# A change to a kernel

A Trainium2 kernel in raw Bass. Each change is traced through the code before it is run; then its result is given, and at the end why.

## The inputs

From the reference program:

~~~python
kernel_name = 'mk_cond_resid_d2_seqx_r4_108ae1'
~~~

The reference program's inputs, by name, type and shape:

~~~text
x: float32 [8, 256, 1024]
condB_coeff: float32 [8]
itok_B_6_15: int32 [8]
mask_Bx4096x4096_ik1: int32 [8, 1024, 1024]
L0_cond_W: float32 [1024, 1024]
L0_cond_b: float32 [1024]
L1_cond_base_weight: float32 [1024, 1024]
L1_cond_base_bias: float32 [1024]
L1_cond_lora_A_w: float32 [32, 16, 1024]
L1_cond_lora_B_w: float32 [32, 1024, 16]
~~~

## The kernel

This version passes the check below.

~~~python
from contextlib import ExitStack
import concourse.bass as bass
from concourse import mybir
F32 = mybir.dt.float32
F32R = mybir.dt.float32r
I32 = mybir.dt.int32
ALU = mybir.AluOpType
ACT = mybir.ActivationFunctionType
AX_X = mybir.AxisListType.X
P = 128
Q = 32
HALF = 512
def two_layer_kernel(nc, x, coeff, ids, mask, W0, b0, W1, b1, lora_a, lora_b, out):
    NB, S, D = x.shape
    NL, R, _ = lora_a.shape
    KT = D // P
    ST = S // P
    OH = D // HALF
    KG = D // HALF
    TG = HALF // P
    SLOTS = 5
    WS = 4
    UB = 3
    assert (NB, S, D, R) == (8, 256, 1024, 16) and NB * R == P
    last = NB - 1
    pieces = [("x", 0)] + [("w0", 0, p) for p in range(4)]
    for j in range(4):
        pieces += [("m", j), ("w0", 1, j)]
    pieces += [("x", 1)]
    for j in range(4):
        pieces += [("m", 4 + j), ("w1", 0, j)]
    pieces += [("a",), ("b",), ("b1",)] + [("w1", 1, p) for p in range(4)]
    LEAD = len(pieces)
    batch_pieces = [("x", 0), ("x", 1)] + [("m", k) for k in range(KT)]
    PER = len(batch_pieces)
    assert PER % SLOTS == 0
    WEIGHT = {"x": 64, "m": 16, "w0": 16, "w1": 16, "a": 16 * NB, "b": 16 * NB, "b1": 16}
    place, filled = {}, [0] * SLOTS
    for n, piece in enumerate(pieces):
        filled[n % SLOTS] += WEIGHT[piece[0]]
        place[piece] = (n % SLOTS, filled[n % SLOTS])
    def slot_of(j):
        return (LEAD + j) % SLOTS
    gain = [sum(WEIGHT[batch_pieces[j][0]] for j in range(PER) if slot_of(j) == s) for s in range(SLOTS)]
    def landed_at(b, piece):
        if isinstance(b, int) and b == 0:
            return place[piece]
        j = batch_pieces.index(piece)
        s = slot_of(j)
        upto = sum(WEIGHT[batch_pieces[i][0]] for i in range(j + 1) if slot_of(i) == s)
        return s, (b - 1) * gain[s] + filled[s] + upto
    units = []
    for p in range(4):
        units += [("w0", 0, p, h) for h in range(2)]
    for j in range(4):
        units += [("w0", 1, j, h) for h in range(2)]
    for j in range(4):
        units += [("w1", 0, j, h) for h in range(2)]
    units += [("a", 0), ("a", 1), ("b", 0), ("b", 1)]
    for p in range(4):
        units += [("w1", 1, p, h) for h in range(2)]
    number = {u: n for n, u in enumerate(units)}
    W0_UNITS = sum(u[0] == "w0" for u in units)
    scratch_a = nc.dram_tensor("adapter_a_parts", [NB, P, KT * 2 * R], F32).ap()
    scratch_b = nc.dram_tensor("adapter_b_parts", [2, P, D], F32).ap()
    with ExitStack() as ctx:
        def sb(name, shape, dt=F32):
            return ctx.enter_context(nc.sbuf_tensor(name, shape, dt))
        def sem(name):
            return ctx.enter_context(nc.semaphore(name))
        load = sb("load", [P, SLOTS, D])
        w0t = sb("w0t", [P, KT, D])
        w1hi = sb("w1hi", [P, KT, D], F32R)
        w1lo = sb("w1lo", [P, KT, D], F32R)
        whi = sb("whi", [P, WS, D], F32R)
        wlo = sb("wlo", [P, WS, D], F32R)
        xt = sb("xt", [P, TG, S])
        xhi = sb("xhi", [P, KT, S], F32R)
        xlo = sb("xlo", [P, KT, S], F32R)
        xy = sb("xy", [P, 2, ST, D])
        yhi = sb("yhi", [P, ST, KT, P], F32R)
        ylo = sb("ylo", [P, ST, KT, P], F32R)
        bias0 = sb("bias0", [P, D])
        bias1lo = sb("bias1lo", [P, D], F32R)
        cs = sb("cs", [P, NB])
        id_row = sb("id_row", [1, NB], I32)
        ident = sb("ident", [P, P])
        at = sb("at", [P, 2, KT, 2 * R], F32R)
        bt = sb("bt", [P, 2, D], F32R)
        hsum = sb("hsum", [P, ST, R])
        ht = sb("ht", [P, S], F32R)
        a_stage = yhi[:, :, :, :].rearrange("p s k m -> p (s k m)").rearrange("p (b k r) -> p b k r", b=NB, k=KT)
        b_stage = ylo[:, :, :, :].rearrange("p s k m -> p (s k m)").rearrange("p (h o) -> p h o", h=2)
        b_sorted_view = xt[:, :, :].rearrange("p t m -> p (t m)")
        ps = ctx.enter_context(nc.psum_tensor("ps", [P, 8, HALF], F32))
        ACC, ZB, TR, SM = 0, 4, 6, 7
        UNIT_BANKS = (ZB, ZB + 1, TR)
        HT0 = 128
        landed = [sem(f"landed{s}") for s in range(SLOTS)]
        ids_in = sem("ids_in")
        coeff_in = sem("coeff_in")
        bias0_in = sem("bias0_in")
        x_in = sem("x_in")
        parts_stored = sem("parts_stored")
        bias1_moved = sem("bias1_moved")
        at_in = sem("at_in")
        bt_in = sem("bt_in")
        z_stored = sem("z_stored")
        ident_set = sem("ident_set")
        zeros_set = sem("zeros_set")
        ones_set = sem("ones_set")
        xb_added = sem("xb_added")
        unit_turned = sem("unit_turned")
        w0_copied = sem("w0_copied")
        parts_hi = sem("parts_hi")
        parts_lo = sem("parts_lo")
        b_sorted = sem("b_sorted")
        bias1_hi = sem("bias1_hi")
        bias1_lo = sem("bias1_lo")
        x_turned = sem("x_turned")
        x_hi = sem("x_hi")
        x_lo = sem("x_lo")
        sign_made = sem("sign_made")
        w_made = sem("w_made")
        w_hi = sem("w_hi")
        w_lo = sem("w_lo")
        w_used = sem("w_used")
        acc_done = sem("acc_done")
        y_made = sem("y_made")
        y_turned = sem("y_turned")
        y_hi = sem("y_hi")
        y_lo = sem("y_lo")
        h_done = sem("h_done")
        h_summed = sem("h_summed")
        h_turned = sem("h_turned")
        h_hi = sem("h_hi")
        h_lo = sem("h_lo")
        z_done = sem("z_done")
        z_made = sem("z_made")
        block = ctx.enter_context(nc.Block())
        def arrived(eng, b, piece):
            s, v = landed_at(b, piece)
            eng.wait_ge(landed[s], v)
            return s
        def split_count(u):
            return u + 1 - min(u + 1, W0_UNITS)
        def split_views(u, part):
            kind = units[u][0]
            bank = ps[:, UNIT_BANKS[u % UB], :]
            if kind == "w1":
                _, g, p, h = units[u]
                k0 = g * TG + 2 * h
                w = (w1hi, w1lo)[part]
                return w[:, k0:k0 + 2, 2 * P * p:2 * P * (p + 1)], bank.rearrange("p (k o) -> p k o", k=2)
            h = units[u][1]
            if kind == "a":
                dst = a_stage[:, :, 4 * h:4 * h + 4, part * R:(part + 1) * R].rearrange("p b k r -> p k b r")
                return dst, bank.rearrange("p (k b r) -> p k b r", k=4, b=NB)
            dst = b_stage[:, part, :].rearrange("p (m o) -> p o m", o=8)[:, 4 * h:4 * h + 4, :]
            return dst, bank.rearrange("p (o m) -> p o m", o=4)
        @block.sync
        def _(sp):
            names = []
            def start(s, b, piece):
                kind = piece[0]
                if kind == "x":
                    for a in range(4):
                        c0 = piece[1] * HALF + a * P
                        src = x[bass.ds(b, 1), :, c0:c0 + P].rearrange("e (n q) f -> (e q) n f", q=Q)
                        dst = load[a * Q:(a + 1) * Q, s, :].rearrange("q (n f) -> q n f", f=P)
                        sp.dma_start(dst, src).then_inc(landed[s], 16)
                elif kind == "m":
                    g, t = piece[1] // TG, piece[1] % TG
                    src = mask[bass.ds(b, 1)].rearrange("e (g j t) o -> (e g) t j o", g=KG, t=TG)[g, t]
                    sp.dma_start(load[:, s, :].bitcast(I32), src).then_inc(landed[s], 16)
                elif kind in ("w0", "w1"):
                    w = W0 if kind == "w0" else W1
                    _, g, p = piece
                    src = w[2 * P * p:2 * P * (p + 1), g * HALF:(g + 1) * HALF].rearrange("(t q) f -> q t f", q=P)
                    sp.dma_start(load[:, s, :].rearrange("p (t f) -> p t f", t=2), src).then_inc(landed[s], 16)
                elif kind == "a":
                    for e in range(NB):
                        src = lora_a[bass.ds(names[e], 1)].rearrange("e r d -> (e r) d")
                        sp.dma_start(load[e * R:(e + 1) * R, s, :], src).then_inc(landed[s], 16)
                elif kind == "b":
                    for e in range(NB):
                        src = lora_b[bass.ds(names[e], 1)].rearrange("e (p o) r -> (e p) (o r)", p=P)
                        sp.dma_start(load[:, s, e * P:(e + 1) * P], src).then_inc(landed[s], 16)
                else:
                    sp.dma_start(load[96:97, s, :], b1.rearrange("(e o) -> e o", e=1)).then_inc(landed[s], 16)
            def slot_free(b, piece):
                kind = piece[0]
                if kind == "x":
                    sp.wait_ge(x_turned, 2 * b + piece[1] + 1)
                elif kind == "m":
                    sp.wait_ge(w_lo, KT * b + piece[1] + 1)
                elif kind == "b1":
                    sp.wait_ge(bias1_lo, 1)
                elif kind == "b":
                    sp.wait_ge(b_sorted, 1)
                else:
                    sp.wait_ge(unit_turned, number[(*piece, 1)] + 1)
            def start_batch_piece(b, j, first):
                if j >= SLOTS:
                    slot_free(b, batch_pieces[j - SLOTS])
                elif first:
                    slot_free(0, pieces[LEAD + j - SLOTS])
                else:
                    slot_free(b - 1, batch_pieces[PER + j - SLOTS])
                start(slot_of(j), b, batch_pieces[j])
            def load_rows(b, p, wait):
                if wait:
                    sp.wait_ge(z_stored, 64 * (b - 1))
                src = x[bass.ds(b, 1)].rearrange("e (t q) d -> (e q) t d", q=P)
                sp.dma_start(xy[:, p], src).then_inc(x_in, 16)
            def load_adapter(b, p, wait):
                if wait:
                    sp.wait_ge(z_done, 4 * (b - 1))
                src = scratch_a[bass.ds(b, 1)].rearrange("e p f -> (e p) f")
                sp.dma_start(at[:, p].rearrange("p k r -> p (k r)").bitcast(F32), src).then_inc(at_in, 16)
                for row, part in ((0, 0), (32, 0), (64, 1)):
                    src = scratch_b[part, bass.ds(b * R, R), :]
                    sp.dma_start(bt[row:row + R, p, :].bitcast(F32), src).then_inc(bt_in, 16)
            def store_z(b, p, st, oh):
                sp.wait_ge(z_made, 4 * b + 2 * st + oh + 1)
                dst = out[bass.ds(b, 1), st * P:(st + 1) * P, oh * HALF:(oh + 1) * HALF].rearrange("e q o -> (e q) o")
                sp.dma_start(dst, xy[:, p, st, oh * HALF:(oh + 1) * HALF]).then_inc(z_stored, 16)
            def step(b, p, first=False, end=False):
                q = 1 - p
                if not end:
                    for j in range(5):
                        start_batch_piece(b + 1, j, first)
                    start_batch_piece(b + 1, 5, first)
                    start_batch_piece(b + 1, 6, first)
                if not first:
                    store_z(b - 1, q, 1, 0)
                if not end:
                    start_batch_piece(b + 1, 7, first)
                if not first:
                    store_z(b - 1, q, 1, 1)
                if not end:
                    start_batch_piece(b + 1, 8, first)
                    load_rows(b + 1, q, not first)
                    load_adapter(b + 1, q, not first)
                store_z(b, p, 0, 0)
                if not end:
                    start_batch_piece(b + 1, 9, first)
                store_z(b, p, 0, 1)
            sp.dma_start(id_row[:, :], ids.rearrange("(e b) -> e b", e=1)).then_inc(ids_in, 16)
            for n, piece in enumerate(pieces):
                if n >= SLOTS:
                    slot_free(0, pieces[n - SLOTS])
                if n == 5:
                    sp.dma_start(cs[:, :], coeff.rearrange("(e b) -> e b", e=1).to_broadcast([P, NB])).then_inc(coeff_in, 16)
                if piece == ("a",):
                    sp.wait_ge(ids_in, 16)
                    for e in range(NB):
                        names.append(sp.value_load(id_row[0:1, e:e + 1], min_val=0, max_val=NL - 1))
                start(n % SLOTS, 0, piece)
                if piece == ("m", 4):
                    sp.dma_start(bias0[:, :], b0.rearrange("(e o) -> e o", e=1).to_broadcast([P, D])).then_inc(bias0_in, 16)
                    load_rows(0, 0, False)
            sp.wait_ge(parts_lo, split_count(number[("b", 1)]))
            sp.dma_start(scratch_a.rearrange("b p f -> p b f"), a_stage.rearrange("p b k r -> p b (k r)").bitcast(F32)).then_inc(parts_stored, 16)
            sp.dma_start(scratch_b.rearrange("h p o -> p h o"), b_stage.bitcast(F32)).then_inc(parts_stored, 16)
            sp.wait_ge(bias1_lo, 1)
            sp.wait_ge(zeros_set, 1)
            sp.wait_ge(bias1_hi, 2)
            for p in range(2):
                sp.dma_start(bt[97:98, p, :].bitcast(F32), bias1lo[96:97, :].bitcast(F32)).then_inc(bias1_moved, 16)
            sp.wait_ge(parts_stored, 32)
            load_adapter(0, 0, False)
            step(0, 0, first=True)
            with sp.Fori(0, (NB - 2) // 2) as i:
                step(2 * i + 1, 1)
                step(2 * i + 2, 0)
            step(last, 1, end=True)
            store_z(last, 1, 1, 0)
            store_z(last, 1, 1, 1)
            sp.wait_ge(z_stored, 64 * NB)
        @block.gpsimd
        def _(pool):
            nc.gpsimd.memset(ident[:, :], 0.0).then_inc(ident_set, 1)
            pool.wait_ge(ident_set, 1)
            nc.gpsimd.affine_select(out=ident[:, :], in_=ident[:, :], compare_op=ALU.not_equal, fill=1.0, base=0,
                                    pattern=[[-1, P]], channel_multiplier=1).then_inc(ident_set, 1)
            pool.wait_ge(ident_set, 2)
            nc.gpsimd.memset(bt[:, :, :].bitcast(F32), 0.0).then_inc(zeros_set, 1)
            pool.wait_ge(zeros_set, 1)
            nc.gpsimd.memset(ht[:, :].bitcast(F32), 0.0).then_inc(zeros_set, 1)
            pool.wait_ge(zeros_set, 2)
            nc.gpsimd.memset(ht[96:98, :].bitcast(F32), 1.0).then_inc(ones_set, 1)
            pool.wait_ge(ones_set, 1)
            pool.wait_ge(bias0_in, 16)
            def add_bias0(b, p):
                pool.wait_ge(x_in, 16 * (b + 1))
                for st in range(ST):
                    pool.wait_ge(xb_added, 2 * b + st)
                    nc.gpsimd.tensor_tensor(xy[:, p, st, :], xy[:, p, st, :], bias0[:, :], ALU.add).then_inc(xb_added, 1)
            add_bias0(0, 0)
            with pool.Fori(0, (NB - 2) // 2) as i:
                add_bias0(2 * i + 1, 1)
                add_bias0(2 * i + 2, 0)
            add_bias0(last, 1)
        @block.scalar
        def _(act):
            def copy_w0(u):
                _, g, p, h = units[u]
                act.wait_ge(unit_turned, u + 1)
                k0 = g * TG + 2 * h
                nc.scalar.activation(w0t[:, k0:k0 + 2, 2 * P * p:2 * P * (p + 1)],
                                     ps[:, UNIT_BANKS[u % UB], :].rearrange("p (k o) -> p k o", k=2),
                                     ACT.Copy).then_inc(w0_copied, 1)
            def split_hi(u):
                act.wait_ge(unit_turned, u + 1)
                dst, src = split_views(u, 0)
                nc.scalar.activation(dst, src, ACT.Copy).then_inc(parts_hi, 1)
            def sign(b, k):
                s = arrived(act, b, ("m", k))
                nc.scalar.activation(load[:, s, :], load[:, s, :].bitcast(I32), ACT.Copy,
                                     bias=-1.0, scale=2.0).then_inc(sign_made, 1)
            def chunk_hi(b, k, first=False):
                s, _ = landed_at(b, ("m", k))
                act.wait_ge(w_made, KT * b + k + 1)
                if not (first and k < WS):
                    act.wait_ge(w_used, KT * b + k + 1 - WS)
                nc.scalar.activation(whi[:, k % WS, :], load[:, s, :], ACT.Copy).then_inc(w_hi, 1)
            def rows_hi(b, g, first=False):
                act.wait_ge(x_turned, 2 * b + g + 1)
                if not first:
                    act.wait_ge(w_used, KT * b)
                nc.scalar.activation(xhi[:, g * TG:(g + 1) * TG, :], xt[:, :, :], ACT.Copy).then_inc(x_hi, 1)
            def y_parts_hi(b, st, g):
                act.wait_ge(y_turned, 4 * b + 2 * st + g + 1)
                nc.scalar.activation(yhi[:, st, g * TG:(g + 1) * TG, :],
                                     ps[:, TR, :].rearrange("p (k m) -> p k m", k=TG), ACT.Copy).then_inc(y_hi, 1)
            def h_parts_hi(b, st):
                act.wait_ge(h_turned, 2 * b + st + 1)
                for row in (0, 64):
                    nc.scalar.activation(ht[row:row + R, st * P:(st + 1) * P],
                                         ps[0:R, SM, HT0 + st * P:HT0 + (st + 1) * P], ACT.Copy).then_inc(h_hi, 1)
            def step(b, first=False, end=False):
                if not first:
                    sign(b, 7)
                    chunk_hi(b, 4)
                    y_parts_hi(b - 1, 1, 0)
                    chunk_hi(b, 5)
                    y_parts_hi(b - 1, 1, 1)
                    if not end:
                        sign(b + 1, 0)
                    chunk_hi(b, 6)
                    h_parts_hi(b - 1, 1)
                    if not end:
                        sign(b + 1, 1)
                    chunk_hi(b, 7)
                else:
                    sign(b + 1, 0)
                    sign(b + 1, 1)
                if not end:
                    sign(b + 1, 2)
                    rows_hi(b + 1, 0)
                    rows_hi(b + 1, 1)
                    sign(b + 1, 3)
                    chunk_hi(b + 1, 0)
                y_parts_hi(b, 0, 0)
                if not end:
                    sign(b + 1, 4)
                    chunk_hi(b + 1, 1)
                y_parts_hi(b, 0, 1)
                if not end:
                    sign(b + 1, 5)
                h_parts_hi(b, 0)
                if not end:
                    chunk_hi(b + 1, 2)
                    sign(b + 1, 6)
                    chunk_hi(b + 1, 3)
            rows_hi(0, 0, first=True)
            for u in range(8):
                copy_w0(u)
            for j in range(4):
                sign(0, j)
                copy_w0(8 + 2 * j)
                copy_w0(9 + 2 * j)
                chunk_hi(0, j, first=True)
            rows_hi(0, 1, first=True)
            for j in range(4):
                sign(0, 4 + j)
                split_hi(W0_UNITS + 2 * j)
                split_hi(W0_UNITS + 2 * j + 1)
                chunk_hi(0, 4 + j, first=True)
            s = arrived(act, 0, ("b",))
            act.wait_ge(x_lo, 2)
            nc.scalar.activation(b_sorted_view.rearrange("p (o b r) -> p o b r", o=8, b=NB),
                                 load[:, s, :].rearrange("p (b o r) -> p o b r", b=NB, o=8),
                                 ACT.Copy).then_inc(b_sorted, 1)
            for u in range(number[("a", 0)], number[("b", 1)] + 1):
                split_hi(u)
            s = arrived(act, 0, ("b1",))
            act.wait_ge(zeros_set, 1)
            for p in range(2):
                nc.scalar.activation(bt[96:97, p, :], load[96:97, s, :], ACT.Copy).then_inc(bias1_hi, 1)
            for u in range(number[("b", 1)] + 1, len(units)):
                split_hi(u)
            act.wait_ge(parts_stored, 32)
            act.wait_ge(ones_set, 1)
            step(0, first=True)
            with act.Fori(0, (NB - 2) // 2) as i:
                step(2 * i + 1)
                step(2 * i + 2)
            step(last, end=True)
            y_parts_hi(last, 1, 0)
            y_parts_hi(last, 1, 1)
            h_parts_hi(last, 1)
        @block.vector
        def _(dve):
            def split_lo(u):
                dve.wait_ge(parts_hi, split_count(u))
                hi, src = split_views(u, 0)
                lo, _ = split_views(u, 1)
                nc.vector.tensor_tensor(lo, src, hi.bitcast(F32), ALU.subtract).then_inc(parts_lo, 1)
            def turn_rows(b, g):
                s = arrived(dve, b, ("x", g))
                if not (isinstance(b, int) and b == 0 and g == 0):
                    dve.wait_ge(x_lo, 2 * b + g)
                nc.vector.transpose(xt[:, :, :].rearrange("p t (n q) -> p n t q", q=Q),
                                    load[:, s, :].rearrange("p (n i t) -> p n t i", t=TG, i=Q)).then_inc(x_turned, 1)
            def rows_lo(b, g):
                dve.wait_ge(x_hi, 2 * b + g + 1)
                k = slice(g * TG, (g + 1) * TG)
                nc.vector.tensor_tensor(xlo[:, k, :], xt[:, :, :], xhi[:, k, :].bitcast(F32),
                                        ALU.subtract).then_inc(x_lo, 1)
            def make_w(b, k):
                s, _ = landed_at(b, ("m", k))
                dve.wait_ge(sign_made, KT * b + k + 1)
                nc.vector.scalar_tensor_tensor(load[:, s, :], load[:, s, :], cs[:, bass.ds(b, 1)], w0t[:, k, :],
                                               ALU.mult, ALU.add).then_inc(w_made, 1)
            def chunk_lo(b, k):
                s, _ = landed_at(b, ("m", k))
                dve.wait_ge(w_hi, KT * b + k + 1)
                nc.vector.tensor_tensor(wlo[:, k % WS, :], load[:, s, :], whi[:, k % WS, :].bitcast(F32),
                                        ALU.subtract).then_inc(w_lo, 1)
            def make_y(b, p, st, oh):
                dve.wait_ge(xb_added, 2 * b + st + 1)
                if (st, oh) == (ST - 1, OH - 1):
                    dve.wait_ge(w_used, KT * (b + 1))
                else:
                    dve.wait_ge(acc_done, 3 * b + 2 * st + oh + 1)
                rows = xy[:, p, st, oh * HALF:(oh + 1) * HALF]
                nc.vector.tensor_tensor(rows, ps[:, ACC + 2 * st + oh, :], rows, ALU.add).then_inc(y_made, 1)
            def y_parts_lo(b, st, g):
                dve.wait_ge(y_hi, 4 * b + 2 * st + g + 1)
                k = slice(g * TG, (g + 1) * TG)
                nc.vector.tensor_tensor(ylo[:, st, k, :], ps[:, TR, :].rearrange("p (k m) -> p k m", k=TG),
                                        yhi[:, st, k, :].bitcast(F32), ALU.subtract).then_inc(y_lo, 1)
            def sum_h(b, st):
                dve.wait_ge(h_done, 2 * b + st + 1)
                nc.vector.tensor_reduce(hsum[:, st, :],
                                        ps[:, SM, st * 2 * R:(st + 1) * 2 * R].rearrange("p (j r) -> p r j", j=2),
                                        AX_X, ALU.add).then_inc(h_summed, 1)
            def h_parts_lo(b, st):
                dve.wait_ge(h_hi, 2 * (2 * b + st + 1))
                nc.vector.tensor_tensor(ht[32:32 + R, st * P:(st + 1) * P],
                                        ps[0:R, SM, HT0 + st * P:HT0 + (st + 1) * P],
                                        ht[0:R, st * P:(st + 1) * P].bitcast(F32), ALU.subtract).then_inc(h_lo, 1)
            def make_z(b, p, st, oh):
                dve.wait_ge(z_done, 4 * b + 2 * st + oh + 1)
                rows = xy[:, p, st, oh * HALF:(oh + 1) * HALF]
                nc.vector.tensor_tensor(rows, ps[:, ZB + oh, :], rows, ALU.add).then_inc(z_made, 1)
            def step(b, p, first=False, end=False):
                q = 1 - p
                if not first:
                    make_w(b, 7)
                    chunk_lo(b, 4)
                    y_parts_lo(b - 1, 1, 0)
                    chunk_lo(b, 5)
                    y_parts_lo(b - 1, 1, 1)
                    if not end:
                        make_w(b + 1, 0)
                    chunk_lo(b, 6)
                    sum_h(b - 1, 1)
                    h_parts_lo(b - 1, 1)
                    if not end:
                        make_w(b + 1, 1)
                    chunk_lo(b, 7)
                    if not end:
                        make_w(b + 1, 2)
                        turn_rows(b + 1, 0)
                    make_y(b, p, 0, 0)
                    make_y(b, p, 0, 1)
                else:
                    make_w(b + 1, 0)
                    make_w(b + 1, 1)
                    make_w(b + 1, 2)
                    turn_rows(b + 1, 0)
                if not end:
                    rows_lo(b + 1, 0)
                if not first:
                    make_y(b, p, 1, 0)
                    make_y(b, p, 1, 1)
                if not end:
                    turn_rows(b + 1, 1)
                    rows_lo(b + 1, 1)
                    make_w(b + 1, 3)
                    chunk_lo(b + 1, 0)
                if not first:
                    make_z(b - 1, q, 1, 0)
                y_parts_lo(b, 0, 0)
                if not end:
                    make_w(b + 1, 4)
                    chunk_lo(b + 1, 1)
                y_parts_lo(b, 0, 1)
                if not end:
                    make_w(b + 1, 5)
                if not first:
                    make_z(b - 1, q, 1, 1)
                sum_h(b, 0)
                h_parts_lo(b, 0)
                if not end:
                    chunk_lo(b + 1, 2)
                    make_w(b + 1, 6)
                    chunk_lo(b + 1, 3)
                make_z(b, p, 0, 0)
                if end:
                    y_parts_lo(b, 1, 0)
                    y_parts_lo(b, 1, 1)
                make_z(b, p, 0, 1)
            turn_rows(0, 0)
            rows_lo(0, 0)
            dve.wait_ge(coeff_in, 16)
            for j in range(4):
                if j == 0:
                    dve.wait_ge(w0_copied, W0_UNITS // 2)
                make_w(0, j)
                chunk_lo(0, j)
            turn_rows(0, 1)
            rows_lo(0, 1)
            dve.wait_ge(w0_copied, W0_UNITS)
            for j in range(4):
                make_w(0, 4 + j)
                split_lo(W0_UNITS + 2 * j)
                split_lo(W0_UNITS + 2 * j + 1)
                chunk_lo(0, 4 + j)
            for u in range(number[("a", 0)], number[("b", 1)] + 1):
                split_lo(u)
            s, _ = place[("b1",)]
            dve.wait_ge(bias1_hi, 1)
            nc.vector.tensor_tensor(bias1lo[96:97, :], load[96:97, s, :], bt[96:97, 0, :].bitcast(F32),
                                    ALU.subtract).then_inc(bias1_lo, 1)
            for st in range(ST):
                for oh in range(OH):
                    make_y(0, 0, st, oh)
            for u in range(number[("b", 1)] + 1, len(units)):
                split_lo(u)
            step(0, 0, first=True)
            with dve.Fori(0, (NB - 2) // 2) as i:
                step(2 * i + 1, 1)
                step(2 * i + 2, 0)
            step(last, 1, end=True)
            sum_h(last, 1)
            h_parts_lo(last, 1)
            make_z(last, 1, 1, 0)
            make_z(last, 1, 1, 1)
        @block.tensor
        def _(pe):
            def turn_unit(u):
                bank = UNIT_BANKS[u % UB]
                if u >= UB:
                    if u - UB < W0_UNITS:
                        pe.wait_ge(w0_copied, u - UB + 1)
                    else:
                        pe.wait_ge(parts_lo, split_count(u - UB))
                unit = units[u]
                if unit[0] == "b":
                    pe.wait_ge(b_sorted, 1)
                else:
                    s = arrived(pe, 0, unit[:-1])
                if unit[0] in ("w0", "w1"):
                    h = unit[3]
                    raw = load[:, s, :].rearrange("p (t f) -> p t f", t=2)
                    for t in range(2):
                        if unit[0] == "w0":
                            src = raw[:, t, :].rearrange("p (j c) -> p c j", c=TG)
                            cut = [src[:, 2 * h + c] for c in range(2)]
                        else:
                            cut = [raw[:, t, (2 * h + c) * P:(2 * h + c + 1) * P] for c in range(2)]
                        for c in range(2):
                            at0 = c * 2 * P + t * P
                            op = nc.tensor.transpose(ps[:, bank, at0:at0 + P], cut[c], ident[:, :])
                else:
                    h = unit[1]
                    for c in range(4):
                        if unit[0] == "a":
                            src = load[:, s, (4 * h + c) * P:(4 * h + c + 1) * P]
                        else:
                            src = b_sorted_view[:, (4 * h + c) * P:(4 * h + c + 1) * P]
                        op = nc.tensor.transpose(ps[:, bank, c * P:(c + 1) * P], src, ident[:, :])
                op.then_inc(unit_turned, 1)
            def layer1(b, k, first=False):
                if k % TG == 0:
                    pe.wait_ge(x_lo, 2 * b + k // TG + 1)
                if k == 0 and not first:
                    pe.wait_ge(y_made, 4 * b)
                pe.wait_ge(w_lo, KT * b + k + 1)
                s = k % WS
                for st in range(ST):
                    rows = slice(st * P, (st + 1) * P)
                    for n, (xa, wa) in enumerate(((xhi, whi), (xhi, wlo), (xlo, whi))):
                        for oh in range(OH):
                            op = nc.tensor.matmul(ps[:, ACC + 2 * st + oh, :], xa[:, k, rows],
                                                  wa[:, s, oh * HALF:(oh + 1) * HALF],
                                                  start=(k == 0 and n == 0), stop=(k == KT - 1 and n == 2))
                            if k == KT - 1 and n == 2 and (st, oh) != (ST - 1, OH - 1):
                                op.then_inc(acc_done, 1)
                op.then_inc(w_used, 1)
            def turn_y(b, p, st, g):
                pe.wait_ge(y_made, 4 * b + 2 * st + g + 1)
                n = 4 * b + 2 * st + g
                if isinstance(n, int) and n == 0:
                    pe.wait_ge(parts_lo, split_count(len(units) - 1))
                else:
                    pe.wait_ge(y_lo, n)
                for c in range(TG):
                    k = g * TG + c
                    op = nc.tensor.transpose(ps[:, TR, c * P:(c + 1) * P], xy[:, p, st, k * P:(k + 1) * P], ident[:, :])
                op.then_inc(y_turned, 1)
            def adapter_h(b, p, st):
                pe.wait_ge(at_in, 16 * (b + 1))
                pe.wait_ge(y_lo, 4 * b + 2 * st + 2)
                c0 = st * 2 * R
                for k in range(KT):
                    nc.tensor.matmul(ps[:, SM, c0:c0 + 2 * R], yhi[:, st, k, :], at[:, p, k, :],
                                     start=(k == 0), stop=False, skip_group_check=True)
                    op = nc.tensor.matmul(ps[:, SM, c0:c0 + R], ylo[:, st, k, :], at[:, p, k, 0:R],
                                          start=False, stop=(k == KT - 1), skip_group_check=True)
                op.then_inc(h_done, 1)
            def turn_h(b, st):
                pe.wait_ge(h_summed, 2 * b + st + 1)
                nc.tensor.transpose(ps[0:R, SM, HT0 + st * P:HT0 + (st + 1) * P], hsum[:, st, :],
                                    ident[:, :]).then_inc(h_turned, 1)
            def layer2(b, p, st, oh, ks=range(KT), first=False):
                n = 4 * b + 2 * st + oh
                for k in ks:
                    if k == 0:
                        pe.wait_ge(y_lo, 4 * b + 2 * st + 2)
                        if not first:
                            pe.wait_ge(z_made, n - 1)
                    for i, (ya, wa) in enumerate(((yhi, w1hi), (yhi, w1lo), (ylo, w1hi))):
                        nc.tensor.matmul(ps[:, ZB + oh, :], ya[:, st, k, :], wa[:, k, oh * HALF:(oh + 1) * HALF],
                                         start=(k == 0 and i == 0), stop=False)
                if ks[-1] == KT - 1:
                    pe.wait_ge(bt_in, 48 * (b + 1))
                    pe.wait_ge(h_lo, 2 * b + st + 1)
                    nc.tensor.matmul(ps[:, ZB + oh, :], ht[:, st * P:(st + 1) * P], bt[:, p, oh * HALF:(oh + 1) * HALF],
                                     start=False, stop=True).then_inc(z_done, 1)
            def step(b, p, end=False):
                q = 1 - p
                layer1(b, 0)
                layer1(b, 1)
                turn_y(b - 1, q, 1, 0)
                layer1(b, 2)
                turn_y(b - 1, q, 1, 1)
                layer1(b, 3)
                layer1(b, 4)
                adapter_h(b - 1, q, 1)
                layer1(b, 5)
                turn_h(b - 1, 1)
                layer1(b, 6)
                layer1(b, 7)
                layer2(b - 1, q, 1, 0)
                turn_y(b, p, 0, 0)
                layer2(b - 1, q, 1, 1, range(0, 4))
                turn_y(b, p, 0, 1)
                layer2(b - 1, q, 1, 1, range(4, 8))
                adapter_h(b, p, 0)
                layer2(b, p, 0, 0, range(0, 3))
                turn_h(b, 0)
                layer2(b, p, 0, 0, range(3, 8))
                if end:
                    turn_y(b, p, 1, 0)
                    layer2(b, p, 0, 1, range(0, 4))
                    turn_y(b, p, 1, 1)
                    layer2(b, p, 0, 1, range(4, 8))
                else:
                    layer2(b, p, 0, 1)
            pe.wait_ge(ident_set, 2)
            for u in range(8):
                turn_unit(u)
            for k in range(4):
                turn_unit(8 + 2 * k)
                turn_unit(9 + 2 * k)
                layer1(0, k, first=True)
            for k in range(4, 8):
                turn_unit(8 + 2 * k)
                turn_unit(9 + 2 * k)
                layer1(0, k, first=True)
            for u in range(24, len(units)):
                turn_unit(u)
            turn_y(0, 0, 0, 0)
            turn_y(0, 0, 0, 1)
            adapter_h(0, 0, 0)
            pe.wait_ge(parts_lo, split_count(len(units) - 1))
            layer2(0, 0, 0, 0, range(0, 3), first=True)
            turn_h(0, 0)
            pe.wait_ge(bias1_hi, 2)
            pe.wait_ge(bias1_moved, 32)
            layer2(0, 0, 0, 0, range(3, 8), first=True)
            layer2(0, 0, 0, 1, first=True)
            with pe.Fori(0, (NB - 2) // 2) as i:
                step(2 * i + 1, 1)
                step(2 * i + 2, 0)
            step(last, 1, end=True)
            adapter_h(last, 1, 1)
            layer2(last, 1, 1, 0, range(0, 3))
            turn_h(last, 1)
            layer2(last, 1, 1, 0, range(3, 8))
            layer2(last, 1, 1, 1)
_INS = ["x", "condB_coeff", "itok_B_6_15", "mask_Bx4096x4096_ik1", "L0_cond_W", "L0_cond_b",
        "L1_cond_base_weight", "L1_cond_base_bias", "L1_cond_lora_A_w", "L1_cond_lora_B_w"]
_OUTS = [((8, 256, 1024), "float32")]
def kernel(**inputs):
    import numpy as _np
    import concourse.bacc as _bacc
    from concourse import mybir as _mybir
    from concourse.bass_utils import run_bass_kernel_spmd as _run
    nc = _bacc.Bacc("TRN2", target_bir_lowering=False, num_devices=1, dynamic_dma_scratch_size=1024)
    arrays, args = {}, []
    for name in _INS:
        a = _np.ascontiguousarray(inputs[name])
        arrays[f"in_{name}_dram"] = a
        args.append(nc.dram_tensor(f"in_{name}_dram", a.shape, _mybir.dt.from_np(a.dtype), kind="ExternalInput").ap())
    for i, (shape, dtype) in enumerate(_OUTS):
        dt = _mybir.dt.from_np(_np.dtype(dtype))
        args.append(nc.dram_tensor(f"out_{i}_dram", shape, dt, kind="ExternalOutput").ap())
    two_layer_kernel(nc, *args)
    r = _run(nc, [arrays], core_ids=[0])
    got = tuple(r.results[0][f"out_{i}_dram"] for i in range(len(_OUTS)))
    return got[0]
~~~

## The check

Each version is built for the chip and then run in the instruction-level simulator with its race detector on. The run must end, and the outputs must be finite and agree with the reference within bounds. A version can fail by a data race, a semaphore race, a deadlock, NaN or inf, wrong values, a read of memory that it has not written, or a refusal by the build. The simulator fills memory that was never written with NaN and refuses most reads of bytes that still belong to an earlier tile.

## Change 1, to the kernel above

~~~diff
--- before.py
+++ after.py
@@ -20,10 +20,9 @@
     TG = HALF // P
     SLOTS = 5
     WS = 4
-    UB = 3
     assert (NB, S, D, R) == (8, 256, 1024, 16) and NB * R == P
     last = NB - 1
-    pieces = [("x", 0)] + [("w0", 0, p) for p in range(4)]
+    pieces = [("w0", 0, p) for p in range(4)] + [("x", 0)]
     for j in range(4):
         pieces += [("m", j), ("w0", 1, j)]
     pieces += [("x", 1)]
@@ -31,7 +30,8 @@
         pieces += [("m", 4 + j), ("w1", 0, j)]
     pieces += [("a",), ("b",), ("b1",)] + [("w1", 1, p) for p in range(4)]
     LEAD = len(pieces)
-    batch_pieces = [("x", 0), ("x", 1)] + [("m", k) for k in range(KT)]
+    batch_pieces = [("m", 0), ("m", 1), ("x", 0), ("m", 2), ("m", 3),
+                    ("m", 4), ("m", 5), ("x", 1), ("m", 6), ("m", 7)]
     PER = len(batch_pieces)
     assert PER % SLOTS == 0
     WEIGHT = {"x": 64, "m": 16, "w0": 16, "w1": 16, "a": 16 * NB, "b": 16 * NB, "b1": 16}
@@ -94,8 +94,8 @@
         b_sorted_view = xt[:, :, :].rearrange("p t m -> p (t m)")
         ps = ctx.enter_context(nc.psum_tensor("ps", [P, 8, HALF], F32))
         ACC, ZB, TR, SM = 0, 4, 6, 7
-        UNIT_BANKS = (ZB, ZB + 1, TR)
         HT0 = 128
+        unit_bank = [ZB + u % 3 if u <= number[("b", 1)] else ZB + u % 2 for u in range(len(units))]
         landed = [sem(f"landed{s}") for s in range(SLOTS)]
         ids_in = sem("ids_in")
         coeff_in = sem("coeff_in")
@@ -146,7 +146,7 @@
             return u + 1 - min(u + 1, W0_UNITS)
         def split_views(u, part):
             kind = units[u][0]
-            bank = ps[:, UNIT_BANKS[u % UB], :]
+            bank = ps[:, unit_bank[u], :]
             if kind == "w1":
                 _, g, p, h = units[u]
                 k0 = g * TG + 2 * h
@@ -228,23 +228,18 @@
             def step(b, p, first=False, end=False):
                 q = 1 - p
                 if not end:
-                    for j in range(5):
+                    for j in range(9):
                         start_batch_piece(b + 1, j, first)
-                    start_batch_piece(b + 1, 5, first)
-                    start_batch_piece(b + 1, 6, first)
                 if not first:
                     store_z(b - 1, q, 1, 0)
                 if not end:
-                    start_batch_piece(b + 1, 7, first)
+                    start_batch_piece(b + 1, 9, first)
                 if not first:
                     store_z(b - 1, q, 1, 1)
                 if not end:
-                    start_batch_piece(b + 1, 8, first)
                     load_rows(b + 1, q, not first)
                     load_adapter(b + 1, q, not first)
                 store_z(b, p, 0, 0)
-                if not end:
-                    start_batch_piece(b + 1, 9, first)
                 store_z(b, p, 0, 1)
             sp.dma_start(id_row[:, :], ids.rearrange("(e b) -> e b", e=1)).then_inc(ids_in, 16)
             for n, piece in enumerate(pieces):
@@ -309,7 +304,7 @@
                 act.wait_ge(unit_turned, u + 1)
                 k0 = g * TG + 2 * h
                 nc.scalar.activation(w0t[:, k0:k0 + 2, 2 * P * p:2 * P * (p + 1)],
-                                     ps[:, UNIT_BANKS[u % UB], :].rearrange("p (k o) -> p k o", k=2),
+                                     ps[:, unit_bank[u], :].rearrange("p (k o) -> p k o", k=2),
                                      ACT.Copy).then_inc(w0_copied, 1)
             def split_hi(u):
                 act.wait_ge(unit_turned, u + 1)
@@ -340,54 +335,70 @@
                     nc.scalar.activation(ht[row:row + R, st * P:(st + 1) * P],
                                          ps[0:R, SM, HT0 + st * P:HT0 + (st + 1) * P], ACT.Copy).then_inc(h_hi, 1)
             def step(b, first=False, end=False):
-                if not first:
-                    sign(b, 7)
+                if first:
+                    y_parts_hi(b, 0, 0)
+                    y_parts_hi(b, 0, 1)
+                    for u in range(number[("b", 1)] + 1, len(units)):
+                        split_hi(u)
+                    h_parts_hi(b, 0)
+                    rows_hi(b + 1, 0)
+                    for k in range(3):
+                        sign(b + 1, k)
+                        chunk_hi(b + 1, k)
+                        if k == 0:
+                            rows_hi(b + 1, 1)
+                else:
                     chunk_hi(b, 4)
                     y_parts_hi(b - 1, 1, 0)
                     chunk_hi(b, 5)
                     y_parts_hi(b - 1, 1, 1)
+                    chunk_hi(b, 6)
                     if not end:
                         sign(b + 1, 0)
-                    chunk_hi(b, 6)
                     h_parts_hi(b - 1, 1)
+                    chunk_hi(b, 7)
                     if not end:
                         sign(b + 1, 1)
-                    chunk_hi(b, 7)
-                else:
-                    sign(b + 1, 0)
-                    sign(b + 1, 1)
-                if not end:
-                    sign(b + 1, 2)
-                    rows_hi(b + 1, 0)
-                    rows_hi(b + 1, 1)
+                        chunk_hi(b + 1, 0)
+                        sign(b + 1, 2)
+                        chunk_hi(b + 1, 1)
+                        sign(b + 1, 3)
+                        chunk_hi(b + 1, 2)
+                        rows_hi(b + 1, 0)
+                        sign(b + 1, 4)
+                        rows_hi(b + 1, 1)
+                    y_parts_hi(b, 0, 0)
+                    if not end:
+                        chunk_hi(b + 1, 3)
+                    y_parts_hi(b, 0, 1)
+                    if not end:
+                        sign(b + 1, 5)
+                    h_parts_hi(b, 0)
+                if first:
                     sign(b + 1, 3)
-                    chunk_hi(b + 1, 0)
-                y_parts_hi(b, 0, 0)
-                if not end:
+                    chunk_hi(b + 1, 3)
                     sign(b + 1, 4)
-                    chunk_hi(b + 1, 1)
-                y_parts_hi(b, 0, 1)
-                if not end:
                     sign(b + 1, 5)
-                h_parts_hi(b, 0)
-                if not end:
-                    chunk_hi(b + 1, 2)
+                if not end:
                     sign(b + 1, 6)
-                    chunk_hi(b + 1, 3)
-            rows_hi(0, 0, first=True)
+                    sign(b + 1, 7)
             for u in range(8):
                 copy_w0(u)
+            sign(0, 0)
+            rows_hi(0, 0, first=True)
             for j in range(4):
-                sign(0, j)
+                sign(0, j + 1)
+                chunk_hi(0, j, first=True)
                 copy_w0(8 + 2 * j)
                 copy_w0(9 + 2 * j)
-                chunk_hi(0, j, first=True)
-            rows_hi(0, 1, first=True)
+                if j == 3:
+                    rows_hi(0, 1, first=True)
             for j in range(4):
-                sign(0, 4 + j)
+                if j < 3:
+                    sign(0, 5 + j)
+                chunk_hi(0, 4 + j, first=True)
                 split_hi(W0_UNITS + 2 * j)
                 split_hi(W0_UNITS + 2 * j + 1)
-                chunk_hi(0, 4 + j, first=True)
             s = arrived(act, 0, ("b",))
             act.wait_ge(x_lo, 2)
             nc.scalar.activation(b_sorted_view.rearrange("p (o b r) -> p o b r", o=8, b=NB),
@@ -399,8 +410,6 @@
             act.wait_ge(zeros_set, 1)
             for p in range(2):
                 nc.scalar.activation(bt[96:97, p, :], load[96:97, s, :], ACT.Copy).then_inc(bias1_hi, 1)
-            for u in range(number[("b", 1)] + 1, len(units)):
-                split_hi(u)
             act.wait_ge(parts_stored, 32)
             act.wait_ge(ones_set, 1)
             step(0, first=True)
@@ -468,68 +477,85 @@
                 nc.vector.tensor_tensor(rows, ps[:, ZB + oh, :], rows, ALU.add).then_inc(z_made, 1)
             def step(b, p, first=False, end=False):
                 q = 1 - p
-                if not first:
-                    make_w(b, 7)
-                    chunk_lo(b, 4)
-                    y_parts_lo(b - 1, 1, 0)
-                    chunk_lo(b, 5)
-                    y_parts_lo(b - 1, 1, 1)
-                    if not end:
-                        make_w(b + 1, 0)
-                    chunk_lo(b, 6)
-                    sum_h(b - 1, 1)
-                    h_parts_lo(b - 1, 1)
-                    if not end:
-                        make_w(b + 1, 1)
-                    chunk_lo(b, 7)
-                    if not end:
-                        make_w(b + 1, 2)
-                        turn_rows(b + 1, 0)
-                    make_y(b, p, 0, 0)
-                    make_y(b, p, 0, 1)
-                else:
+                if first:
+                    y_parts_lo(b, 0, 0)
+                    y_parts_lo(b, 0, 1)
+                    for u in range(number[("b", 1)] + 1, len(units)):
+                        split_lo(u)
+                    sum_h(b, 0)
+                    h_parts_lo(b, 0)
+                    turn_rows(b + 1, 0)
+                    rows_lo(b + 1, 0)
                     make_w(b + 1, 0)
-                    make_w(b + 1, 1)
-                    make_w(b + 1, 2)
-                    turn_rows(b + 1, 0)
-                if not end:
-                    rows_lo(b + 1, 0)
-                if not first:
-                    make_y(b, p, 1, 0)
-                    make_y(b, p, 1, 1)
-                if not end:
+                    chunk_lo(b + 1, 0)
                     turn_rows(b + 1, 1)
                     rows_lo(b + 1, 1)
+                    make_w(b + 1, 1)
+                    chunk_lo(b + 1, 1)
+                    make_w(b + 1, 2)
+                    chunk_lo(b + 1, 2)
+                    make_z(b, p, 0, 0)
                     make_w(b + 1, 3)
+                    chunk_lo(b + 1, 3)
+                    make_z(b, p, 0, 1)
+                    for k in range(4, 8):
+                        make_w(b + 1, k)
+                    return
+                chunk_lo(b, 4)
+                y_parts_lo(b - 1, 1, 0)
+                chunk_lo(b, 5)
+                y_parts_lo(b - 1, 1, 1)
+                if not end:
+                    turn_rows(b + 1, 0)
+                chunk_lo(b, 6)
+                if not end:
+                    make_w(b + 1, 0)
+                sum_h(b - 1, 1)
+                chunk_lo(b, 7)
+                h_parts_lo(b - 1, 1)
+                if not end:
                     chunk_lo(b + 1, 0)
-                if not first:
-                    make_z(b - 1, q, 1, 0)
+                    make_w(b + 1, 1)
+                    chunk_lo(b + 1, 1)
+                    make_w(b + 1, 2)
+                    chunk_lo(b + 1, 2)
+                make_y(b, p, 0, 0)
+                make_y(b, p, 0, 1)
+                if not end:
+                    rows_lo(b + 1, 0)
+                make_y(b, p, 1, 0)
+                make_y(b, p, 1, 1)
+                if not end:
+                    turn_rows(b + 1, 1)
+                    make_w(b + 1, 3)
+                make_z(b - 1, q, 1, 0)
+                if not end:
+                    rows_lo(b + 1, 1)
                 y_parts_lo(b, 0, 0)
                 if not end:
+                    chunk_lo(b + 1, 3)
+                y_parts_lo(b, 0, 1)
+                if not end:
                     make_w(b + 1, 4)
-                    chunk_lo(b + 1, 1)
-                y_parts_lo(b, 0, 1)
+                make_z(b - 1, q, 1, 1)
+                sum_h(b, 0)
                 if not end:
                     make_w(b + 1, 5)
-                if not first:
-                    make_z(b - 1, q, 1, 1)
-                sum_h(b, 0)
                 h_parts_lo(b, 0)
                 if not end:
-                    chunk_lo(b + 1, 2)
                     make_w(b + 1, 6)
-                    chunk_lo(b + 1, 3)
                 make_z(b, p, 0, 0)
-                if end:
+                if not end:
+                    make_w(b + 1, 7)
+                else:
                     y_parts_lo(b, 1, 0)
                     y_parts_lo(b, 1, 1)
                 make_z(b, p, 0, 1)
             turn_rows(0, 0)
             rows_lo(0, 0)
             dve.wait_ge(coeff_in, 16)
+            dve.wait_ge(w0_copied, W0_UNITS // 2)
             for j in range(4):
-                if j == 0:
-                    dve.wait_ge(w0_copied, W0_UNITS // 2)
                 make_w(0, j)
                 chunk_lo(0, j)
             turn_rows(0, 1)
@@ -537,9 +563,9 @@
             dve.wait_ge(w0_copied, W0_UNITS)
             for j in range(4):
                 make_w(0, 4 + j)
+                chunk_lo(0, 4 + j)
                 split_lo(W0_UNITS + 2 * j)
                 split_lo(W0_UNITS + 2 * j + 1)
-                chunk_lo(0, 4 + j)
             for u in range(number[("a", 0)], number[("b", 1)] + 1):
                 split_lo(u)
             s, _ = place[("b1",)]
@@ -549,8 +575,6 @@
             for st in range(ST):
                 for oh in range(OH):
                     make_y(0, 0, st, oh)
-            for u in range(number[("b", 1)] + 1, len(units)):
-                split_lo(u)
             step(0, 0, first=True)
             with dve.Fori(0, (NB - 2) // 2) as i:
                 step(2 * i + 1, 1)
@@ -563,12 +587,13 @@
         @block.tensor
         def _(pe):
             def turn_unit(u):
-                bank = UNIT_BANKS[u % UB]
-                if u >= UB:
-                    if u - UB < W0_UNITS:
-                        pe.wait_ge(w0_copied, u - UB + 1)
+                bank = unit_bank[u]
+                before = [v for v in range(u) if unit_bank[v] == bank]
+                if before:
+                    if before[-1] < W0_UNITS:
+                        pe.wait_ge(w0_copied, before[-1] + 1)
                     else:
-                        pe.wait_ge(parts_lo, split_count(u - UB))
+                        pe.wait_ge(parts_lo, split_count(before[-1]))
                 unit = units[u]
                 if unit[0] == "b":
                     pe.wait_ge(b_sorted, 1)
@@ -616,7 +641,7 @@
                 pe.wait_ge(y_made, 4 * b + 2 * st + g + 1)
                 n = 4 * b + 2 * st + g
                 if isinstance(n, int) and n == 0:
-                    pe.wait_ge(parts_lo, split_count(len(units) - 1))
+                    pe.wait_ge(parts_lo, split_count(number[("b", 1)]))
                 else:
                     pe.wait_ge(y_lo, n)
                 for c in range(TG):
@@ -685,18 +710,19 @@
             pe.wait_ge(ident_set, 2)
             for u in range(8):
                 turn_unit(u)
-            for k in range(4):
-                turn_unit(8 + 2 * k)
-                turn_unit(9 + 2 * k)
+            for u in (8, 9):
+                turn_unit(u)
+            for k in range(8):
+                if k < 7:
+                    turn_unit(10 + 2 * k)
+                    turn_unit(11 + 2 * k)
                 layer1(0, k, first=True)
-            for k in range(4, 8):
-                turn_unit(8 + 2 * k)
-                turn_unit(9 + 2 * k)
-                layer1(0, k, first=True)
-            for u in range(24, len(units)):
+            for u in range(24, number[("b", 1)] + 1):
                 turn_unit(u)
             turn_y(0, 0, 0, 0)
             turn_y(0, 0, 0, 1)
+            for u in range(number[("b", 1)] + 1, len(units)):
+                turn_unit(u)
             adapter_h(0, 0, 0)
             pe.wait_ge(parts_lo, split_count(len(units) - 1))
             layer2(0, 0, 0, 0, range(0, 3), first=True)
~~~

### Trace

1. The hunks, in order.
 - `UB` goes. `pieces` puts the four W0 pieces before `("x", 0)`. `batch_pieces` becomes m0, m1, x0, m2, m3, m4, m5, x1, m6, m7. These touch the five `load` slots and the `landed` counts.
 - `unit_bank` replaces `UNIT_BANKS`: PSUM banks 4, 5, 6 up to unit 27, then banks 4, 5. `split_views` and `copy_w0` use it.
 - The sync `step` issues j = 0..8 in a row, then j = 9 after a store.
 - The scalar `step` and prologue are reordered. The W1 second-half splits move into `step(0)`.
 - The vector `step` and prologue are reordered, with a separate `first` branch.
 - `turn_unit` finds the earlier user of its bank by search. `turn_y` n = 0 waits for unit 27 only. The tensor prologue turns units one layer ahead and moves units 28..35 behind `turn_y`.

2. Prologue slots. `LEAD` = 5 + 8 + 1 + 8 + 3 + 4 = 29. By n: 0–3 w0(0,p), 4 x0, 5 m0, 6 w0(1,0), 7 m1, 8 w0(1,1), 9 m2, 10 w0(1,2), 11 m3, 12 w0(1,3), 13 x1, 14 m4, 15 w1(0,0), 16 m5, 17 w1(0,1), 18 m6, 19 w1(0,2), 20 m7, 21 w1(0,3), 22 a, 23 b, 24 b1, 25–28 w1(1,p). Each reuse waits for piece n-5, and `place` is computed from the same list, so counts and slots agree.

3. Does the tensor lookahead lock the prologue? Units 10, 11 need n = 8, free after w0(0,3) is turned. Units 12, 13 come after layer 0 and need n = 10, which waits `w_lo` 1. On scalar, `sign(0, 1)` needs n = 7, and `sign(0, 2)` needs n = 9, which waits `x_turned` 1. `sign(0, 4)` needs n = 14, which waits `w_lo` 3, and `chunk_hi(0, 2)` stands earlier on scalar. `copy_w0(14)` needs unit 14, after layer 1, with `w_lo` 2 available. Closed for k = 0..3.

4. Second prologue half. `sign(0, 5)` needs n = 16 (`w_lo` 4), and `chunk_hi(0, 3)` precedes it. `chunk_hi(0, 4)` needs `w_used` 1 and `w_made` 5, and `make_w(0, 4)` waits `w0_copied` 16, all copied before. `split_hi(16)` needs layer 2 done in tensor order, which needs `w_lo` 3. Units 22, 23 need n = 21 (`w_lo` 6) and layer 5. Every wait points to earlier work, so this half drains.

5. Are the unit banks safe? Unit 28 takes bank 4, last used by 27 (27 % 3 = 0), and waits `parts_lo` 28 - 16 = 12. Unit 29 takes bank 5, last used by 25, and waits 10. Unit 30 waits for unit 28, 13. `turn_y(0, 0, 0, 0)` takes bank 6, last used by unit 26, and waits 12. `layer2` on banks 4 and 5 follows `parts_lo` of unit 35. The search names the true previous user each time, so no bank has two owners.

6. Aliases. `yhi` and `ylo` hold `a_stage` and `b_stage`. Scalar waits `parts_stored` 32 before `y_parts_hi(0, 0, 0)`, and `y_parts_lo` waits `y_hi`. `xt` as `b_sorted_view` is last read by unit 27. `turn_rows(1, 0)` stands after `split_lo(27)`, which follows `parts_hi` and `unit_turned`. Closed.

7. Entry into `step(0)`. Sync finishes its pieces, stores the parts and loads the adapter without needing units 28..35. Scalar and vector do y parts, then splits; tensor does `turn_y` twice, then the units. These orders match. `adapter_h`, `sum_h`, `turn_h`, `h_parts_hi` and `h_parts_lo` follow in matching order.

8. Batch 1 loads in `step(0, 0, first=True)`, with `slot_of(j) = (29 + j) % 5`.
 - j0 m0, slot 4, waits `bias1_lo` 1. j1 m1, slot 0; j2 x0, slot 1; j3 m2, slot 2; j4 m3, slot 3: these wait for units of the W1 pieces.
 - j5 m4 calls `slot_free(1, ("m", 0))`: `w_lo` 8 + 0 + 1 = 9.
 - j6 m5 calls `slot_free(1, ("m", 1))`: `w_lo` 8 + 1 + 1 = 10.
 - j7 x1 waits `x_turned` 3.
 The loop `for j in range(9)` issues these in program order, so x1 cannot start before `w_lo` is 10.

9. Who brings `w_lo` to 10? The vector `first` branch reads `turn_rows(b + 1, 0)`, `rows_lo(b + 1, 0)`, `make_w(b + 1, 0)`, `chunk_lo(b + 1, 0)`, `turn_rows(b + 1, 1)`, `rows_lo(b + 1, 1)`, `make_w(b + 1, 1)`, `chunk_lo(b + 1, 1)`. Batch 0 leaves `w_lo` at 8 and `chunk_lo(1, 0)` makes it 9. The tenth increment is `chunk_lo(1, 1)`, behind `turn_rows(1, 1)`.

10. Can `turn_rows(1, 1)` pass without x1? It calls `arrived(dve, 1, ("x", 1))`: slot 1. Prologue pieces in slot 1 are n = 1, 6, 11, 16, 21, 26, each 16, so `filled[1]` = 96. The target is 96 + 64 + 64 = 224. With only x0 landed the semaphore is 160. The vector queue stops there; the Trainium skill describes each engine as its own instruction stream, strict FIFO for this one, so `chunk_lo(1, 1)` cannot overtake.

11. Does another queue break the cycle? Only vector increments `w_lo`, and only sync issues x1. Scalar, after `chunk_hi(1, 0)`, stands at `rows_hi(1, 1)`, waiting `x_turned` 4 from the blocked turn. Tensor finishes batch 0's first-row work as far as it can, runs layer1(1, 0..), and stops at `w_lo` 10. The cycle is closed on every schedule.

12. A middle trip for contrast: in the general vector step, `chunk_lo(b + 1, 0..2)` precede `turn_rows(b + 1, 1)`, so j6 is free by then. Only the first step has the inversion, and it is reached before any loop trip.

13. Weighing: the prologue, bank and alias checks closed, and no earlier race was found. Sync waits for `w_lo` 10 before m5 and x1, while vector waits for x1 before producing that tenth count. It does not depend on timing. The forecast is a hang in `step(0)`, before batch 1 gets its second half of x.

Verdict before the run: it deadlocks (chance of passing: 3 in 100).

### Result

The version deadlocked.

~~~text
DeadlockException: Deadlock detected!
simulate(): machine quiescent with 29 timeline(s) still parked — deadlock:
  core 0 I-1302: parked on SemWait { wait: SyncWait { sync_type: semaphore, id: 101, ant_name: Some("landed1"), wait_mode: sem_ge_imm, wait_value: Some(224), wait_reg: None }, receive_overhead_ns: 11 }
  core 0 I-2139: parked on SemWait { wait: SyncWait { sync_type: semaphore, id: 131, ant_name: Some("w_lo"), wait_mode: sem_ge_reg, wait_value: None, wait_reg: Some("PE_tmp_2136") }, receive_overhead_ns: 29 }
  core 0 I-263: parked on SemWait { wait: SyncWait { sync_type: semaphore, id: 131, ant_name: Some("w_lo"), wait_mode: sem_ge_imm, wait_value: Some(10), wait_reg: None }, receive_overhead_ns: 0 }
  core 0 I-3246: parked on SemWait { wait: SyncWait { sync_type: semaphore, id: 108, ant_name: Some("x_in"), wait_mode: sem_ge_reg, wait_value: None, wait_reg: Some("Pool_tmp_681") }, receive_overhead_ns: 8 }
  core 0 I-853: parked on SemWait { wait: S
~~~

## Trying a fix

Steps 9 to 11 found it: I-1302's `landed1` wait for 224 is `turn_rows(1, 1)`; I-263's `w_lo` wait for 10 precedes m5 and x1. The second-half turn must follow `chunk_lo(1, 1)` on vector, and scalar's `rows_hi(1, 1)` must follow `chunk_hi(1, 1)`.

~~~diff
--- before.py
+++ after.py
@@ -346,5 +346,5 @@
                         sign(b + 1, k)
                         chunk_hi(b + 1, k)
-                        if k == 0:
+                        if k == 1:
                             rows_hi(b + 1, 1)
                 else:
@@ -489,8 +489,8 @@
                     make_w(b + 1, 0)
                     chunk_lo(b + 1, 0)
+                    make_w(b + 1, 1)
+                    chunk_lo(b + 1, 1)
                     turn_rows(b + 1, 1)
                     rows_lo(b + 1, 1)
-                    make_w(b + 1, 1)
-                    chunk_lo(b + 1, 1)
                     make_w(b + 1, 2)
                     chunk_lo(b + 1, 2)
~~~

`chunk_lo(1, 1)` now brings `w_lo` to 10 before vector needs x1, and `x_turned` 3 is already made, so sync can issue m5 and x1. Moving only one queue would leave scalar or vector waiting on the other. Slot counts and PSUM owners stay unchanged. The remaining risk is a fault in the reordered loop trips, which the hang hid; their waits recount without a cycle. Chance of passing: 91 in 100.

The patched version passed the check.

The pass confirms that the cycle is gone and that the loop order, left unchanged, completes; the patched version was not run on a chip. The patch cures the fault. It changes the first step alone, where the second x half is now turned after `chunk_lo(1, 1)`; the loop trips already turned it after that chunk. The cause's "must follow" is too strong: by the code, sync issuing j = 7 before j = 6 would also break the cycle, though no run tested that or either hunk alone.

## Why change 1 failed

The deciding rule comes from the code: each engine's program blocks at an unmet wait, so a load must not be issued behind a slot release that can be produced only after a wait for that same load. The patched version still issues x1 behind the tenth `w_lo`, but vector now makes that count before it waits for x1. Before the change both x pieces stood at j = 0 and 1, ahead of any mask piece that waits for batch 1's `w_lo`. A chip would hang too; the Trainium skill's page on debugging hangs names unsatisfiable semaphore waits as a cause.

The trace in hindsight. The forecast of a hang was right, and steps 8 to 10 decided it.

Step 11 is borne out by a further wait on `w_lo`, likely tensor's, whose value sits in a register that the message does not print. The scalar wait on `x_turned` follows from the code, but the visible part of the message does not show it.

The prologue checks of steps 3 and 4 are supported, since the run got past the prologue into batch 1. Step 12's general order was not reached in the failing run; the patched version leaves it unchanged and completes.

To carry over. When a load order shared by several engines is rearranged, check for each load which slot releases come before it in the issuing queue, and that all of those releases can be made before that load has arrived, taking a separately written first step on its own.
